# Convolution block, attention and a top-two mixture of experts on images

A Trainium2 kernel in raw Bass, and a series of changes to it. Each change is traced through the code, then its result is given.

Sixteen images run through a software pipeline of SLOTS_A = 25 slots, in which each engine's stream works on different images at fixed lags for convolution residual, normalisation, attention and routing. Every step increments a semaphore per stage and engine, and `wait_for` turns a step name and an image number into a count on it. The vector engine interleaves generators (`inverse_roots`, `route_top`, `route_choose`, `route_slots`) through `chains`, the pool queue scatters normalised rows by expert into `norm_rows`, and unfilled expert tiles are padded by DMA. The vector engine then builds a tile table, and a second phase loads tiles of 128 rows, runs the expert layers and adds the results into `out`. Buffers of the first phase give their SBUF bytes to those of the second, so semaphore counts also protect that reuse.

## The inputs

The reference program's inputs, by name, type and shape:

~~~text
x: float32 [16, 256, 14, 14]
L0_conv_w1: float32 [64, 256, 1, 1]
L0_conv_b1: float32 [64]
L0_conv_g1: float32 [64]
L0_conv_be1: float32 [64]
L0_conv_w2: float32 [64, 64, 3, 3]
L0_conv_b2: float32 [64]
L0_conv_g2: float32 [64]
L0_conv_be2: float32 [64]
L0_conv_w3: float32 [256, 64, 1, 1]
L0_conv_b3: float32 [256]
L0_conv_g3: float32 [256]
L0_conv_be3: float32 [256]
L0_conv_residual_scale: float32 [1]
L1_attn_w_qkv: float32 [256, 768]
L1_attn_w_out: float32 [256, 256]
L1_attn_b_out: float32 [256]
L1_ffn_gate_w: float32 [256, 8]
L1_ffn_gate_b: float32 [8]
L1_ffn_w1: float32 [8, 256, 1024]
L1_ffn_b1: float32 [8, 1024]
L1_ffn_w2: float32 [8, 1024, 256]
L1_ffn_b2: float32 [8, 256]
~~~

## The kernel

This version passes the check below. Parts that the changes do not touch are left out, as marked.

~~~python
from contextlib import ExitStack
import concourse.bass as bass
from concourse import mybir
F32 = mybir.dt.float32
I32 = mybir.dt.int32
FR = mybir.dt.float32r
U32 = mybir.dt.uint32
ALU = mybir.AluOpType
ACT = mybir.ActivationFunctionType
X = mybir.AxisListType.X
B, C, HW, SIDE = 16, 256, 196, 14
TOKENS = B * HW
MID = 64
HALF = HW // 2
TILES = B * 2
CHUNKS = 8
CW = 2 * HW
HEADS, DH = 16, 16
E, FF = 8, 1024
BN_EPS = LN_EPS = 1e-5
COLS = -(-TOKENS // 128) + 1
NONE = E * COLS
ROW = C + E + 1
SLOTS = (2 * TOKENS - E) // 128 + E
W1HI, W1LO, W2HI, W2LO = 0, 2 * FF, 4 * FF, 6 * FF
WSET = 8 * FF
BSET = FF + C
UNITS = 2 * E
UW = 2 * FF
EARLY = 2
LAG = {"in": 0, "norm": 1, "qkv": 2, "soft": 3, "ctx": 4, "out": 5, "norm2": 6}
STEPS = {
# ... lines 33 to 46 left out
ROUTE_LAG = 8
SLOTS_A = B + 9
RING = 8
XR, YS = 8, 4
SOON = 4
def after(stage, engine, name, i):
    steps = STEPS[stage][engine]
    return i * len(steps) + steps.index(name) + 1
def moe_block(nc, x, w1t, w2t, w3t, norms, res_scale, wqkv, wout, bout, gate_w, gate_b, ew1, ew2, eb, out):
    split_w = nc.dram_tensor("split_weights", [E, 128, 2, 2 * UW], F32, kind="Internal").ap()
    norm_rows = nc.dram_tensor("rows_by_expert", [128 * (NONE + 1), ROW], F32, kind="Internal").ap()
    ctx = ExitStack()
    with ctx:
        def sb(name, shape, dt=F32):
            return ctx.enter_context(nc.sbuf_tensor(name, shape, dt))
        def sem(name):
            return ctx.enter_context(nc.semaphore(name))
# ... lines 64 to 97 left out
        padrow = sb("padrow", [128, ROW])
        pad_at = sb("pad_at", [HALF, E], I32)
        cnti = sb("cnti", [128, 2, E], I32)
        ntl = sb("ntl", [128, 6, E])
        whole = sb("whole", [128, SOON, E])
        late = sb("late", [128, SOON])
        latei = sb("latei", [128, SOON], I32)
        lt = sb("lt", [128, E, E])
        big = sb("big", [128, 2, 64, E])
        iot = big[:, 0].rearrange("p a e -> p (a e)")[:, 0:64].bitcast(I32)
        tb = sb("tb", [128, 5, 64])
        tbi = sb("tbi", [128, 2, 64], I32)
        packed = sb("packed", [128, 2, SLOTS // 4])
# ... lines 111 to 120 left out
        with ExitStack() as scope:
            def mem(name, shape, dt=F32):
                return scope.enter_context(nc.sbuf_tensor(name, shape, dt))
# ... lines 124 to 130 left out
            w3s = mem("w3s", [128, C])
            w3h = mem("w3h", [128, C], FR)
            w3l = mem("w3l", [128, C], FR)
        with ExitStack() as scope:
            def mem(name, shape):
                return scope.enter_context(nc.sbuf_tensor(name, shape, F32))
            tc = mem("tc", [128, 2, 2, HW])
            xh = mem("xh", [HALF, 2, 2, C])
            qe = mem("qe", [HALF, 2, 2 * C])
            qn = mem("qn", [HALF, 2, 2 * C])
            ek = mem("ek", [128, 2, 2, HW])
            vT = mem("vT", [128, 3, 2, HW])
            ekt = mem("ekt", [HALF, 2, 2, C])
            cT = mem("cT", [128, 2, 2, 128])
            pr = mem("pr", [128, 2, 2, C])
            xT2 = mem("xT2", [128, 2, 2, HW])
            rows = mem("rows", [HALF, RING, 2, ROW])
        xr = sb("xr", [128, XR, ROW])
        xrTh = sb("xrTh", [128, 2, C], FR)
        xrTl = sb("xrTl", [128, 2, C], FR)
        hb = sb("hb", [128, 2, FF])
        hTh = sb("hTh", [128, 2, FF], FR)
        hTl = sb("hTl", [128, 2, FF], FR)
        yb = sb("yb", [128, 2, C])
        ys = sb("ys", [128, YS, C])
        ps = ctx.enter_context(nc.psum_tensor("ps", [128, 8, 512], F32))
# ... lines 157 to 171 left out
        s_cr = sem("conv_products_of_rest_kept")
        s_cs = sem("conv_products_summed")
        s_sp = sem("softplus_steps")
        S = {st: {en: sem(f"{st}_steps_of_{en}") for en in STEPS[st]} for st in STEPS}
        s_rows = [sem(f"rows_sent_to_experts{a}") for a in range(RING // 2)]
        s_tok = sem("token_numbers_written")
        s_ends = [sem(f"expert_ends_padded_by_{n}") for n in ("sync", "act")]
        s_res = sem("residual_written")
        s_padw = sem("padding_written")
        s_cntp = sem("counts_summed")
        s_tab = sem("table_steps")
        s_raw = [sem(f"matrix_loaded{a}") for a in range(2)]
        s_hi = sem("leading_part_made")
# ... lines 185 to 204 left out
        s_go = sem("adding_may_start")
        ps_chunk = lambda c, n=128: ps[0:n, c, 0:CW]
        block = ctx.enter_context(nc.Block())
        def wait_for(eng, stage, engine, name, i):
            if i >= 0:
                eng.wait_ge(S[stage][engine], after(stage, engine, name, i))
        def pad_ends(eng, which):
            eng.wait_ge(s_tab, 1)
            for e in range(which * E // 2, (which + 1) * E // 2):
                at = eng.value_load(pad_at[0:1, e:e + 1], min_val=0, max_val=128 * (NONE - 1))
                eng.dma_start(norm_rows[bass.ds(at, 128), :], padrow[:, :]).then_inc(s_ends[which], 16)
        @block.sync
        def _(sp):
            for q in range(4):
                for k in range(2):
                    sp.dma_start(img[:, 4 * q:4 * q + 4, k * HW:(k + 1) * HW],
                                 x[4 * q:4 * q + 4, k * 128:(k + 1) * 128, :].rearrange("b p n -> p b n")
                                 ).then_inc(s_x[q], 16)
            sp.dma_start(vecs[:, :, :, :], norms).then_inc(s_wc, 16)
            for h in range(2):
                part = slice(h * MID, (h + 1) * MID)
                sp.dma_start(w2s[part, :, :], w2t.rearrange("y x i o -> i (y x) o")).then_inc(s_wc, 16)
                sp.dma_start(w3s[part, :], w3t).then_inc(s_wc, 16)
            sp.dma_start(rs[:, 0:1], res_scale.rearrange("(a b) -> a b", a=1).to_broadcast([128, 1])).then_inc(s_wc, 16)
            def rest_made(u):
                if u < EARLY:
                    sp.wait_ge(s_lo, u + 1)
                else:
                    sp.wait_ge(s_lo_vec, u - EARLY + 1)
            def load_matrix(u):
                if u >= 2:
# ... lines 236 to 239 left out
            def store_parts(u):
                sp.wait_ge(s_hi, u + 1)
                rest_made(u)
                sp.dma_start(split_w[u // 2, :, u % 2, :],
                             wset[:, (u % 2) * 3 * UW + UW:(u % 2 + 1) * 3 * UW].bitcast(F32)).then_inc(s_split[u % 2], 16)
            load_matrix(0)
            load_matrix(1)
            sp.dma_start(wq[:, :, :], wqkv.rearrange("(k p) n -> p k n", p=128)).then_inc(s_wa, 16)
            sp.dma_start(wo[:, :, :], wout.rearrange("(k p) n -> p k n", p=128)).then_inc(s_wa, 16)
            sp.dma_start(gw[:, :, :], gate_w.rearrange("(k p) n -> p k n", p=128)).then_inc(s_wa, 16)
            for j in range(2):
                sp.dma_start(bo2[:, j, :], bout.rearrange("(a n) -> a n", a=1).to_broadcast([HALF, C])).then_inc(s_wa, 16)
            for j in range(4):
                sp.dma_start(gb[:, j, :], gate_b.rearrange("(a n) -> a n", a=1).to_broadcast([HALF, E])).then_inc(s_wa, 16)
            def load_expert(e, end=None):
                p, w = e % 2, WSET // WPARTS
                if e:
                    sp.wait_ge(s_w, LOAD_E * e)
                for n in range(WPARTS):
                    if end is not None and n == 0:
                        sp.wait_ge(s_hb, end * 2)
                    if end is not None and n == WPARTS // 2:
                        sp.wait_ge(s_y1, end)
                    sp.dma_start(wset[:, p * WSET + n * w:p * WSET + (n + 1) * w].bitcast(F32),
                                 split_w[e].rearrange("p m n -> p (m n)")[:, n * w:(n + 1) * w]).then_inc(s_w, 16)
                sp.dma_start(bset[:, p * BSET:(p + 1) * BSET],
                             eb[e:e + 1, :].to_broadcast([128, BSET])).then_inc(s_w, 16)
            sp.wait_ge(s_const, NCONST)
            sp.dma_start(norm_rows[128 * NONE:128 * (NONE + 1), :], padrow[:, :]).then_inc(s_padw, 16)
            sp.dma_start(out[TOKENS:TOKENS + 128, :], padrow[:, 0:C]).then_inc(s_padw, 16)
            def split_step(u):
                store_parts(u)
                if u + 2 < UNITS:
                    load_matrix(u + 2)
            for u in range(EARLY):
                split_step(u)
            for n in range(SLOTS_A):
# ... lines 277 to 279 left out
                if 0 <= i < B:
                    wait_for(sp, "out", "vec", "add", i)
                    sp.dma_start(out[i * HW:(i + 1) * HW, :].rearrange("(j p) d -> p j d", p=HALF),
                                 img[0:HALF, i, 0:2 * C].rearrange("p (j d) -> p j d", j=2)).then_inc(s_res, 16)
                if n == UNITS - EARLY:
                    for a in range(2):
                        sp.wait_ge(s_split[a], 16 * UNITS // 2)
                    load_expert(0)
                if n == UNITS - EARLY + 2:
                    load_expert(1)
            pad_ends(sp, 0)
            sp.wait_ge(s_tab, TAB_STEPS)
            ends = [sp.value_load(last_tile[0:1, e - 2:e - 1], min_val=1, max_val=SLOTS) for e in range(2, E)]
            for e in range(2, E):
                load_expert(e, ends[e - 2])
        @block.gpsimd
        def _(pool):
# ... lines 297 to 325 left out
            assert count[0] == NCONST
            def split_rest(u):
                a = u % 2
                pool.wait_ge(s_hi, u + 1)
                pool.tensor_tensor(part_lo[a], raw[a], part_hi[a].bitcast(F32), ALU.subtract).then_inc(s_lo, 1)
# ... lines 331 to 337 left out
            def norm_bias(i):
                wait_for(pool, "norm", "act", "norm1", i)
                t = img[0:HALF, i, 0:2 * C]
                pool.tensor_tensor(t, t, bo2[:, :, :].rearrange("p j d -> p (j d)"), ALU.add).then_inc(S["norm"]["pool"], 1)
            def soft_q(i):
                p = i % 2
                wait_for(pool, "soft", "vec", "qrec", i)
                wait_for(pool, "ctx", "pe", "ctx", i - 2)
                pool.tensor_tensor(qn[:, p, :].rearrange("p (g d) -> p g d", d=DH),
                                   qe[:, p, :].rearrange("p (g d) -> p g d", d=DH),
                                   qr[:, p, 2, :].unsqueeze(2).to_broadcast([HALF, 2 * HEADS, DH]),
                                   ALU.mult).then_inc(S["soft"]["pool"], 1)
            def send_rows(g, j):
                at = 2 * g % RING + j
                if j == 0:
                    wait_for(pool, "route", "vec", "scale", g)
                    wait_for(pool, "norm2", "act", "norm1", 2 * g + 1)
                    pool.tensor_copy(rows[:, at:at + 2, :, C + E:ROW].bitcast(I32).rearrange("p i j r -> p (i j r)"),
                                     tokid_i[:, 4 * g:4 * g + 4]).then_inc(s_tok, 1)
                    pool.wait_ge(s_tok, g + 1)
                    wait_for(pool, "route", "vec", "slots", g)
                for h in range(2):
                    for k in range(2):
                        t = 2 * j + h
                        pool.indirect_dma_start(norm_rows, bass.IndirectOffsetOnAxis(slot[:, g % 2, k, t:t + 1], 0),
                                                rows[:, at, h, :], None).then_inc(s_rows[g % (RING // 2)], 16)
            pool.wait_ge(s_wa, 9 * 16)
            for n in range(SLOTS_A):
                if 0 <= n - LAG["norm"] < B:
                    norm_bias(n - LAG["norm"])
                if 0 <= n - LAG["soft"] < B:
                    soft_q(n - LAG["soft"])
                if n >= ROUTE_LAG + 2:
                    send_rows((n - ROUTE_LAG - 2) // 2, n % 2)
            send_rows(B // 2 - 1, 1)
            pool.wait_ge(s_res, 16 * B)
            pool.wait_ge(s_padw, 32)
            def add_rows(i, r):
                pool.wait_ge(s_y, i + 1)
                if not isinstance(i, int) or i >= 1:
                    pool.wait_ge(s_add, i * 16)
                pool.sem_inc(s_go, 1)
                pool.indirect_dma_start(out, bass.IndirectOffsetOnAxis(xr[:, r % XR, C + E:ROW].bitcast(U32), 0), ys[:, r % YS, :], None,
                                        compute_op=ALU.add).then_inc(s_add, 16)
# ... lines 382 to 386 left out
        def _(act):
            def split_leading(u):
                a = u % 2
                act.wait_ge(s_raw[a], 16 * (u // 2 + 1))
                if u >= 2:
                    act.wait_ge(s_split[a], 16 * (u // 2))
                act.copy(part_hi[a], raw[a]).then_inc(s_hi, 1)
# ... lines 394 to 428 left out
                p = i % 2
                for k in range(2):
                    wait_for(act, "in", "vec", f"mix{k}", i)
                    act.activation(tc[:, p, k, :], tc[:, p, k, :], ACT.Relu,
                                   bias=coef[:, 2, 1, k:k + 1]).then_inc(S["in"]["act"], 1)
            def in_keep(i):
                wait_for(act, "in", "pe", "turn", i)
                act.copy(img[0:HALF, i, 0:2 * C], psT[0:HALF, :]).then_inc(S["in"]["act"], 1)
            def normalise(stage, which, i, n, out):
                act.wait_ge(S["root"]["vec"], n * len(STEPS["root"]["vec"]))
                for j in range(2):
                    act.activation(out[j], img[0:HALF, i, j * C:(j + 1) * C], ACT.Identity,
                                   scale=sm[:, n % 2, 1, which, j:j + 1],
                                   bias=sm[:, n % 2, 3, which, j:j + 1]).then_inc(S[stage]["act"], 1)
            def norm_norm(i, n):
                wait_for(act, "norm", "pe", "xT", i - 2)
                normalise("norm", 0, i, n, [xh[:, i % 2, j, :] for j in range(2)])
            def norm2_norm(i, n):
                if i >= RING:
                    g = (i - RING) // 2
                    act.wait_ge(s_rows[g % (RING // 2)], 128 * (g // (RING // 2) + 1))
                normalise("norm2", 1, i, n, [rows[:, i % RING, j, 0:C] for j in range(2)])
            def norm_xT(i):
                wait_for(act, "norm", "pe", "xT", i)
                wait_for(act, "qkv", "pe", "k", i - 2)
                act.copy(xT[:, i % 2, :, :].rearrange("p k n -> p (k n)"), psX[:, 0:CW]).then_inc(S["norm"]["act"], 1)
            def soft_v(i):
                wait_for(act, "qkv", "pe", "v", i)
# ... lines 457 to 467 left out
            def soft_kT(i):
                p = i % 2
                wait_for(act, "soft", "pe", "kT", i)
                wait_for(act, "ctx", "pe", "ctx", i - 2)
                act.copy(ekt[:, p, :, :].rearrange("p j d -> p (j d)"), psE[0:HALF, :]).then_inc(S["soft"]["act"], 1)
            def ctx_proj(i):
                wait_for(act, "ctx", "pe", "proj", i)
                wait_for(act, "out", "pe", "out", i - 2)
                act.copy(pr[:, i % 2, :, :].rearrange("p k d -> p (k d)"), psE[:, :]).then_inc(S["ctx"]["act"], 1)
            def norm2_xT(i):
                wait_for(act, "norm2", "pe", "xT", i)
                wait_for(act, "norm2", "pe", "logits", i - 2)
                act.copy(xT2[:, i % 2, :, :].rearrange("p k n -> p (k n)"), psL[:, 0:CW]).then_inc(S["norm2"]["act"], 1)
            def route_exp(g):
                wait_for(act, "route", "vec", "sub", g)
                act.activation(rt[:, 0], rt[:, 0], ACT.Exp).then_inc(S["route"]["act"], 1)
            for n in range(SLOTS_A):
                for stage, do in (("soft", soft_v), ("soft", soft_exps), ("in", in_relu),
                                  ("soft", soft_kT), ("norm2", lambda i: norm2_norm(i, n)),
                                  ("norm", lambda i: norm_norm(i, n)), ("in", in_keep), ("ctx", ctx_proj)):
                    if 0 <= n - LAG[stage] < B:
                        do(n - LAG[stage])
                if n >= ROUTE_LAG and n % 2 == 0 and (n - ROUTE_LAG) // 2 < B // 2:
                    route_exp((n - ROUTE_LAG) // 2)
                if n + EARLY < UNITS:
                    split_leading(n + EARLY)
                for stage, do in (("norm", norm_xT), ("norm2", norm2_xT)):
                    if 0 <= n - LAG[stage] < B:
                        do(n - LAG[stage])
            act.activation(rs[:, 2:3], rs[:, 1:2], ACT.Gelu)
            pad_ends(act, 1)
            act.wait_ge(s_tab, TAB_ROWS)
            for a in range(RING // 2 - 1):
                act.wait_ge(s_rows[a], 128 * len(range(a, B // 2, RING // 2)))
            act.wait_ge(s_padw, 32)
            for a in range(2):
                act.wait_ge(s_ends[a], 16 * E // 2)
            blocks = norm_rows.rearrange("(c p) r -> c p r", p=128)
            def load_rows(i, r):
                column = act.value_load(tbi[0:1, 1, bass.ds(i, 1)], min_val=0, max_val=NONE)
                if i <= SOON:
                    act.wait_ge(s_rows[RING // 2 - 1], 256 if i == SOON else
                                act.value_load(latei[0:1, i:i + 1], min_val=128, max_val=256))
                if not isinstance(i, int) or i >= XR:
                    act.wait_ge(s_go, i - XR + 2 + YS)
                act.dma_start(xr[:, r % XR, :], blocks[bass.ds(column, 1), :, :].rearrange("c p r -> (c p) r")
                              ).then_inc(s_xr[r % XR], 16)
            def turned(i, p):
                act.wait_ge(s_eT, i + 1)
# ... lines 517 to 542 left out
        def _(pe):
# ... lines 544 to 561 left out
            for c in range(CHUNKS):
                for h in range(2):
                    n = 2 * c + h
                    pe.wait_ge(s_ca, CHUNKS + n + 1 if n < 8 else 2 * CHUNKS + n - 7)
                    pe.wait_ge(s_pl, CHUNKS + c + 1)
                    for k, w in enumerate((w3h, w3l)):
# ... lines 568 to 571 left out
            pe.wait_ge(s_const, NCONST)
            pe.wait_ge(s_ca, 4 * CHUNKS)
            def in_turn(i):
                p = i % 2
                wait_for(pe, "in", "act", "relu1", i)
                wait_for(pe, "in", "act", "keep", i - 1)
                for j in range(2):
                    for k in range(2):
                        last = pe.transpose(psT[0:HALF, j * C + k * 128:j * C + (k + 1) * 128],
                                            tc[:, p, k, j * HALF:(j + 1) * HALF], ident[:, :])
                last.then_inc(S["in"]["pe"], 1)
            def norm_xT(i):
                p = i % 2
                wait_for(pe, "norm", "act", "norm1", i)
                wait_for(pe, "norm", "act", "xT", i - 1)
                if i > ROUTE_LAG and i % 2:
                    wait_for(pe, "route", "vec", "pos", (i - ROUTE_LAG) // 2)
                for k in range(2):
                    for j in range(2):
                        last = pe.transpose(psX[:, k * HW + j * HALF:k * HW + (j + 1) * HALF],
                                            xh[:, p, j, k * 128:(k + 1) * 128], ident[0:HALF, 0:HALF])
                last.then_inc(S["norm"]["pe"], 1)
            def qkv_q(i):
                p = i % 2
                wait_for(pe, "norm", "act", "xT", i)
                wait_for(pe, "soft", "vec", "qsub", i - 1)
                for j in range(2):
# ... lines 599 to 602 left out
            def qkv_kv(i, dst, off, free):
                p = i % 2
                wait_for(pe, "norm", "act", "xT", i)
                wait_for(pe, "soft", "act", free, i - 1)
                for h in range(2):
# ... lines 608 to 611 left out
            def soft_kT(i):
                p = i % 2
                wait_for(pe, "soft", "act", "kexp1", i)
                wait_for(pe, "ctx", "act", "proj", i - 2)
                for j in range(2):
                    for h in range(2):
# ... lines 618 to 703 left out
            def expert_of(i):
                return pe.value_load(tbi[0:1, 0, bass.ds(i, 1)], min_val=0, max_val=E - 1)
# ... lines 706 to 755 left out
        def _(dve):
            V, I = nc.vector, s_sp
# ... lines 758 to 765 left out
            def coefficients(m, parts, halves, mult=None):
                P, H = slice(0, parts), slice(0, halves)
# ... lines 768 to 833 left out
            def fill():
                for one in chains:
                    next(one, None)
            def in_mix(i):
                p = i % 2
                wait_for(dve, "in", "pe", "turn", i - 2)
                for k in range(2):
                    V.scalar_tensor_tensor(out=tc[:, p, k, :], in0=img[:, i, (2 + k) * HW:(3 + k) * HW],
                                           scalar=coef[:, 2, 0, k:k + 1], in1=img[:, i, k * HW:(k + 1) * HW],
                                           op0=ALU.mult, op1=ALU.add).then_inc(S["in"]["vec"], 1)
                    fill()
            def stats(stage, which, i, n):
                p = n % 2
                for j in range(2):
                    V.bn_stats(stt[:, which, p, j, :], img[0:HALF, i, j * C:(j + 1) * C]).then_inc(S[stage]["vec"], 1)
                    fill()
                for j in range(2):
                    wait_for(dve, stage, "vec", f"stat{j}", i)
                    V.bn_aggr(mv[:, which, p, j, :], stt[:, which, p, j, :]).then_inc(S[stage]["vec"], 1)
                fill()
                wait_for(dve, stage, "vec", "agg1", i)
            def inverse_roots(n, lo, hi):
                def root(ins):
                    ins.then_inc(S["root"]["vec"], 1)
                    r[0] += 1
                W, q = slice(lo, hi), n % 2
                v, y, t, m = (sm[:, q, a, W, :] for a in range(4))
                if n >= 3:
                    wait_for(dve, "norm", "act", "norm1", min(n - 3, B - 1))
                    wait_for(dve, "norm2", "act", "norm1", n - 2 - LAG["norm2"])
                root(V.tensor_scalar(v, mv[:, W, q, :, 1], LN_EPS, None, ALU.add))
                yield
                dve.wait_ge(S["root"]["vec"], r[0])
                root(V.tensor_scalar(y.bitcast(I32), v.bitcast(I32), 1, -1, ALU.logical_shift_right, ALU.bitwise_xor))
                yield
                dve.wait_ge(S["root"]["vec"], r[0])
                root(V.tensor_scalar(y.bitcast(I32), y.bitcast(I32), MAGIC, None, ALU.add))
                for _ in range(3):
                    yield
                    dve.wait_ge(S["root"]["vec"], r[0])
                    root(V.tensor_tensor(t, y, y, ALU.mult))
                    yield
                    dve.wait_ge(S["root"]["vec"], r[0])
                    root(V.scalar_tensor_tensor(out=t, in0=t, scalar=-0.5, in1=v, op0=ALU.mult, op1=ALU.mult))
                    yield
                    dve.wait_ge(S["root"]["vec"], r[0])
                    root(V.scalar_tensor_tensor(out=y, in0=t, scalar=1.5, in1=y, op0=ALU.add, op1=ALU.mult))
                yield
                dve.wait_ge(S["root"]["vec"], r[0])
                root(V.scalar_tensor_tensor(out=m, in0=mv[:, W, q, :, 0], scalar=-1.0, in1=y,
                                            op0=ALU.mult, op1=ALU.mult))
# ... lines 885 to 900 left out
            def soft_sums(i):
                p = i % 2
                wait_for(dve, "soft", "act", "qexp", i)
                V.tensor_reduce(qr[:, p, 1, :], qe[:, p, :].rearrange("p (g d) -> p g d", d=DH), X,
                                ALU.add).then_inc(S["soft"]["vec"], 1)
                fill()
                wait_for(dve, "soft", "vec", "qsum", i)
                V.reciprocal(qr[:, p, 2, :], qr[:, p, 1, :]).then_inc(S["soft"]["vec"], 1)
                fill()
                V.reciprocal(kx[:, p, 2, :], kx[:, p, 1, :]).then_inc(S["soft"]["vec"], 1)
# ... lines 911 to 923 left out
            def split_rest(u):
                a = u % 2
                dve.wait_ge(s_hi, u + 1)
                V.tensor_tensor(part_lo[a], raw[a], part_hi[a].bitcast(F32), ALU.subtract).then_inc(s_lo_vec, 1)
# ... lines 928 to 938 left out
            def route_choose(g):
                v = rv[:, g % 2]
                wait_for(dve, "norm2", "pe", "logits", 2 * g + 1)
                sig = step("bias", g)
                V.tensor_tensor(L, psL[0:HALF, CW:CW + 32].rearrange("p (t e) -> p t e", e=E), gb[:, :, :],
                                ALU.add).then_inc(*sig)
                yield
                sig = step("max", g, "bias")
                V.tensor_reduce(v[:, 0, :], L, X, ALU.max).then_inc(*sig)
                yield
                sig = step("sub", g, "max")
                V.tensor_tensor(L, L, over(v[:, 0, :]), ALU.subtract).then_inc(*sig)
            def route_top(g):
                v = rv[:, g % 2]
                wait_for(dve, "route", "act", "exp", g)
                sig = step("sum", g)
                V.tensor_reduce(v[:, 1, :], L, X, ALU.add).then_inc(*sig)
                yield
                for t in range(4):
                    sig = step(f"top{t}", g)
                    V.max(top[:, t, :], L[:, t, :]).then_inc(*sig)
                yield
                for t in range(4):
                    sig = step(f"at{t}", g, "top3" if t == 0 else None)
                    V.max_index(topi[:, t, :], top[:, t, :], L[:, t, :]).then_inc(*sig)
                yield
                sig = step("atf", g, "at3")
                V.tensor_copy(topf[:, :, :], topi[:, :, 0:2].rearrange("p t k -> p k t")).then_inc(*sig)
                sig = step("den", g)
                V.scalar_tensor_tensor(out=v[:, 3, :], in0=v[:, 1, :], scalar=1e-9, in1=top[:, :, 0],
                                       op0=ALU.mult, op1=ALU.add).then_inc(*sig)
                yield
                sig = step("den2", g, "den")
                V.tensor_tensor(v[:, 3, :], v[:, 3, :], top[:, :, 1], ALU.add).then_inc(*sig)
                sig = step("ones", g)
                V.tensor_tensor(ones2, expert_id[:, :, :].unsqueeze(1).to_broadcast([HALF, 2, 4, E]),
                                topf[:, :, :].unsqueeze(3).to_broadcast([HALF, 2, 4, E]), ALU.is_equal).then_inc(*sig)
                yield
                sig = step("denr", g, "den2")
                V.reciprocal(v[:, 4, :], v[:, 3, :]).then_inc(*sig)
                wait_for(dve, "route", "pe", "rank", g - 1)
                sig = step("both", g, "ones")
                V.tensor_tensor(both, rt[:, 2], rt[:, 3], ALU.add).then_inc(*sig)
                yield
                sig = step("count", g, "both")
                V.tensor_reduce(v[:, 5:7, :].rearrange("p a t -> p (a t)"), both.rearrange("p t e -> p e t"), X,
                                ALU.add).then_inc(*sig)
                sig = step("comb", g)
                V.tensor_tensor(comb, L, both, ALU.mult).then_inc(*sig)
                yield
                sig = step("run", g, "count")
                V.tensor_tensor(run[:, (g + 1) % 2, :], run[:, g % 2, :], v[:, 5:7, :].rearrange("p a t -> p (a t)"),
                                ALU.add).then_inc(*sig)
                rw = rows[:, (2 * g) % RING:(2 * g) % RING + 2, :, :].rearrange("p i j r -> p (i j) r")
                sig = step("scale", g, "comb")
                V.tensor_tensor(rw[:, :, C:C + E], comb, over(v[:, 4, :]), ALU.mult).then_inc(*sig)
            def route_slots(g):
                v = rv[:, g % 2]
                wait_for(dve, "route", "pe", "rank", g)
                sig = step("pos", g)
                V.tensor_tensor(pos, psX[0:HALF, CW:CW + 32].rearrange("p (t e) -> p t e", e=E),
                                expert_row[:, :, :], ALU.add).then_inc(*sig)
                yield
                sig = step("prods", g, "pos")
                V.tensor_tensor(rt[:, 7:9], pos.unsqueeze(1).to_broadcast([HALF, 2, 4, E]), ones2,
                                ALU.mult).then_inc(*sig)
                yield
                sig = step("sums", g, "prods")
                V.tensor_reduce(v[:, 5:7, :], rt[:, 7:9], X, ALU.add).then_inc(*sig)
                yield
                if g >= 2:
                    dve.wait_ge(s_rows[(g - 2) % (RING // 2)], 128 * ((g - 2) // (RING // 2) + 1))
                sig = step("slots", g, "sums")
                V.tensor_copy(slot[:, g % 2], v[:, 5:7, :]).then_inc(*sig)
            tab = [0]
            def link(ins):
                ins.then_inc(s_tab, 1)
                tab[0] += 1
            def tile_table():
# ... lines 1018 to 1021 left out
                yield
                dve.wait_ge(s_tab, tab[0])
                link(V.tensor_scalar(cnti[:, :, :], cnti[:, :, :], 7, None, ALU.logical_shift_right))
                yield
                dve.wait_ge(s_tab, tab[0])
                link(V.tensor_scalar(ntl[:, 0, :], cnti[:, 0, :], 1.0, None, ALU.max))
                link(V.tensor_copy(ntl[:, 2, :], cnti[:, 1, :]))
                yield
                dve.wait_ge(s_tab, tab[0])
                link(V.tensor_tensor(big[:, 0, 0:E, :], lt[:, :, :], ntl[:, 0, :].unsqueeze(1).to_broadcast([128, E, E]), ALU.mult))
                link(V.tensor_scalar(ntl[:, 3, :], ntl[:, 0, :], -1.0, float(COLS), ALU.mult, ALU.add))
                link(V.tensor_tensor(ntl[:, 4, :], ntl[:, 2, :], ntl[:, 0, :], ALU.subtract))
                yield
                dve.wait_ge(s_tab, tab[0])
                link(V.tensor_reduce(ntl[:, 1, :], big[:, 0, 0:E, :], X, ALU.add))
                yield
                dve.wait_ge(s_tab, tab[0])
                link(V.tensor_tensor(big[:, 0], iotf[:, 0:64].unsqueeze(2).to_broadcast([128, 64, E]),
                                     ntl[:, 1, :].unsqueeze(1).to_broadcast([128, 64, E]), ALU.is_ge))
                link(V.tensor_tensor(ntl[:, 5, :], ntl[:, 1, :], ntl[:, 4, :], ALU.add))
                yield
                dve.wait_ge(s_tab, tab[0])
                link(V.tensor_tensor(big[:, 1], big[:, 0], ntl[:, 3, :].unsqueeze(1).to_broadcast([128, 64, E]), ALU.mult))
                link(V.tensor_tensor(whole[:, :, :], iotf[:, 0:SOON].unsqueeze(2).to_broadcast([128, SOON, E]),
                                     ntl[:, 5, :].unsqueeze(1).to_broadcast([128, SOON, E]), ALU.is_ge))
                yield
                dve.wait_ge(s_tab, tab[0])
                link(V.tensor_reduce(tb[:, 2, :], big[:, 1], X, ALU.add))
                link(V.tensor_tensor(whole[:, :, :], whole[:, :, :], big[:, 0, 0:SOON, :], ALU.subtract))
                yield
                dve.wait_ge(s_tab, tab[0])
                link(V.tensor_tensor(tb[:, 3, :], iotf[:, 0:64], tb[:, 2, :], ALU.add))
                link(V.tensor_reduce(late[:, :], whole[:, :, :], X, ALU.add))
                yield
                dve.wait_ge(s_tab, tab[0])
                link(V.tensor_scalar(tbi[:, 1, :], tb[:, 3, :], float(NONE), None, ALU.min))
                link(V.tensor_scalar(latei[:, :], late[:, :], 128.0, 128.0, ALU.mult, ALU.add))
                assert tab[0] == TAB_ROWS, tab[0]
                yield
                dve.wait_ge(s_tab, tab[0])
                link(V.tensor_reduce(tb[:, 1, :], big[:, 0], X, ALU.add))
                link(V.tensor_copy(last_tile[:, :], ntl[:, 1, :]))
                yield
                dve.wait_ge(s_tab, tab[0])
                link(V.tensor_scalar(tb[:, 4, :], tb[:, 1, :], float(E - 1), None, ALU.min))
                yield
                dve.wait_ge(s_tab, tab[0])
                link(V.tensor_copy(tbi[:, 0, :], tb[:, 4, :]))
                link(V.tensor_copy(tb[:, 0, 2:SLOTS + 2], tb[:, 4, 0:SLOTS]))
                yield
                dve.wait_ge(s_tab, tab[0])
                t5 = tb[:, 0, 0:SLOTS + 4].rearrange("p (g t) -> p g t", t=4)
                N4 = SLOTS // 4
                link(V.tensor_copy(packed[:, 0, 1:N4], t5[:, 1:N4, 0]))
                yield
                dve.wait_ge(s_tab, tab[0])
                for n in range(1, 6):
                    src = t5[:, 1:N4, n] if n < 4 else t5[:, 2:N4 + 1, n - 4]
                    link(V.scalar_tensor_tensor(out=packed[:, n % 2, 1:N4], in0=src, scalar=float(8 ** n),
                                                in1=packed[:, (n + 1) % 2, 1:N4], op0=ALU.mult, op1=ALU.add))
                    yield
                    dve.wait_ge(s_tab, tab[0])
                link(V.tensor_copy(packedi[:, 1:N4], packed[:, 1, 1:N4]))
                yield
                dve.wait_ge(s_tab, tab[0])
                link(V.tensor_tensor(is_expert, tb[:, 4, :].unsqueeze(2).to_broadcast([128, 64, E]),
                                     iotf[:, 0:E].unsqueeze(1).to_broadcast([128, 64, E]), ALU.is_equal))
                yield
                dve.wait_ge(s_tab, tab[0])
            for n in range(SLOTS_A):
                i = {stage: n - LAG[stage] for stage in LAG}
                on = {stage: 0 <= i[stage] < B for stage in LAG}
                g = (n - ROUTE_LAG) // 2
                pair = 0 <= g < B // 2
                if n % 2 == 1 and pair:
                    chains[1] = route_top(g)
                if on["norm"]:
                    wait_for(dve, "in", "act", "keep", i["norm"])
                    stats("norm", 0, i["norm"], n)
                if on["norm2"]:
                    wait_for(dve, "out", "vec", "add", i["norm2"])
                    stats("norm2", 1, i["norm2"], n)
                if on["norm"] or on["norm2"]:
                    chains[0] = inverse_roots(n, 0 if on["norm"] else 1, 2 if on["norm2"] else 1)
                    fill()
                if on["soft"]:
                    soft_maxes(i["soft"])
                if on["out"]:
                    out_add(i["out"])
                    fill()
                if on["in"]:
                    in_mix(i["in"])
                if EARLY <= n - 1 + EARLY < UNITS:
                    split_rest(n - 1 + EARLY)
                if n % 2 == 0 and g >= 1:
                    chains[1] = route_slots(g - 1)
                for _ in chains[0]:
                    next(chains[1], None)
                if on["ctx"]:
                    ctx_ctx(i["ctx"])
                    fill()
                if n % 2 == 0 and pair:
                    for _ in chains[1]:
                        pass
                    chains[1] = route_choose(g)
                    fill()
                if on["soft"]:
                    soft_sums(i["soft"])
                if n == SLOTS_A - 1:
                    chains[0] = tile_table()
                for _ in chains[1]:
                    next(chains[0], None)
            for _ in chains[0]:
# ... lines 1135 to 1151 left out
            def bias_hidden(i, p, e):
                off = (e & 1) * BSET
                for h in range(2):
                    dve.wait_ge(s_h, 2 * i + h + 1)
                    V.tensor_tensor(hb[:, p, h * 512:(h + 1) * 512], ps[:, 1 + h, :],
                                    bset[:, bass.ds(off + h * 512, 512)], ALU.add).then_inc(s_hb, 1)
            def finish(i, p, b, e):
                off = (e & 1) * BSET
                dve.wait_ge(s_yp, i + 1)
                V.tensor_tensor(yb[:, p, :], ps[:, 5, 0:C], bset[:, bass.ds(off + FF, C)], ALU.add).then_inc(s_y1, 1)
                if not isinstance(i, int) or i >= 2:
                    dve.wait_ge(s_go, i + 2)
                dve.wait_ge(s_y1, i + 1)
                dve.wait_ge(s_meta, i + 1)
                V.tensor_scalar(ys[:, b % YS, :], yb[:, p, :], meta[:, p:p + 1], None, ALU.mult).then_inc(s_y, 1)
            def keep_row_ends(i, p, b, late):
                dve.wait_ge(s_xr[b], (i // XR + 1) * 16 if isinstance(i, int) else late)
# ... lines 1169 to 1172 left out
                V.tensor_tensor(wsel[:, :], xr[:, b, C:C + E],
                                is_expert[:, bass.ds(i, 1), :].rearrange("p a e -> p (a e)"), ALU.mult).then_inc(s_ws, 1)
                dve.wait_ge(s_ws, i + 1)
                V.tensor_reduce(meta[:, p:p + 1], wsel[:, :], X, ALU.add).then_inc(s_meta, 1)
            def vec_slot(m, b, before=None, e=None, now=None, late=None):
                st, p = isinstance(m, int), b % 2
                if before is None:
# ... lines 1180 to 1199 left out
            vec_slot(SLOTS + 1, 1)
NCONST = 25
WPARTS = 4
LOAD_E = 16 * (WPARTS + 1)
NCW = 6
MAGIC = 0x5F3759DF + 1
TAB_ROWS = 20
TAB_STEPS = 33
_NAMES = ["x", "w1t", "w2t", "w3t", "norms", "res_scale", "wqkv", "wout", "bout", "gate_w", "gate_b", "ew1", "ew2", "eb"]
def kernel(x, L0_conv_w1, L0_conv_b1, L0_conv_g1, L0_conv_be1, L0_conv_w2, L0_conv_b2, L0_conv_g2, L0_conv_be2,
           L0_conv_w3, L0_conv_b3, L0_conv_g3, L0_conv_be3, L0_conv_residual_scale, L1_attn_w_qkv, L1_attn_w_out,
           L1_attn_b_out, L1_ffn_gate_w, L1_ffn_gate_b, L1_ffn_w1, L1_ffn_b1, L1_ffn_w2, L1_ffn_b2):
    import numpy as np
    import concourse.bacc as bacc
    from concourse.bass_utils import run_bass_kernel_spmd
    vectors = [[L0_conv_b1, L0_conv_g1, L0_conv_be1], [L0_conv_b2, L0_conv_g2, L0_conv_be2],
               [L0_conv_b3, L0_conv_g3, L0_conv_be3]]
    norms = np.zeros((128, 3, 3, 2), np.float32)
    for n, v in enumerate(vectors[0]):
        norms[0:MID, 0, n, 0] = norms[MID:128, 0, n, 0] = np.asarray(v)
        norms[0:MID, 1, n, 0] = norms[MID:128, 1, n, 0] = np.asarray(vectors[1][n])
    for n, v in enumerate(vectors[2]):
        norms[:, 2, n, :] = np.asarray(v).reshape(2, 128).T
    values = [
        np.asarray(x).reshape(B, C, HW),
        np.asarray(L0_conv_w1).reshape(MID, C).T,
        np.asarray(L0_conv_w2).transpose(2, 3, 1, 0),
        np.asarray(L0_conv_w3).reshape(C, MID).T, norms,
        L0_conv_residual_scale, L1_attn_w_qkv, L1_attn_w_out, L1_attn_b_out,
        L1_ffn_gate_w, L1_ffn_gate_b, L1_ffn_w1, L1_ffn_w2,
        np.concatenate([np.asarray(L1_ffn_b1), np.asarray(L1_ffn_b2)], axis=1),
    ]
    nc = bacc.Bacc("TRN2", target_bir_lowering=False, num_devices=1)
    arrays, args = {}, []
    for name, value in zip(_NAMES, values):
        a = np.ascontiguousarray(value)
        arrays[f"in_{name}"] = a
        args.append(nc.dram_tensor(f"in_{name}", a.shape, mybir.dt.from_np(a.dtype), kind="ExternalInput").ap())
    args.append(nc.dram_tensor("out_0", (TOKENS + 128, C), F32, kind="ExternalOutput").ap())
    moe_block(nc, *args)
    r = run_bass_kernel_spmd(nc, [arrays], core_ids=[0])
    tokens = np.asarray(r.results[0]["out_0"])[:TOKENS]
    return np.ascontiguousarray(tokens.reshape(B, HW, C).transpose(0, 2, 1)).reshape(B, C, SIDE, SIDE)
~~~

## The check

Each version is built for the chip and then run in the instruction-level simulator with its race detector on. The run must end, and the outputs must be finite and agree with the reference within bounds. A version can fail by a data race (a PSUM bank conflict among them), a semaphore race, a deadlock, NaN or inf, wrong values, a read of memory that it has not written, or a refusal by the build. The simulator fills memory that was never written with NaN and refuses most reads of bytes that still belong to an earlier tile.

## Change 1, to the kernel above

~~~diff
--- before.py
+++ after.py
@@ -101,7 +101,7 @@
         ntl = sb("ntl", [128, 6, E])
         whole = sb("whole", [128, SOON, E])
         late = sb("late", [128, SOON])
-        latei = sb("latei", [128, SOON], I32)
+        latei = sb("latei", [128, 2, SOON], I32)
         lt = sb("lt", [128, E, E])
         big = sb("big", [128, 2, 64, E])
         iot = big[:, 0].rearrange("p a e -> p (a e)")[:, 0:64].bitcast(I32)
@@ -175,7 +175,7 @@
         S = {st: {en: sem(f"{st}_steps_of_{en}") for en in STEPS[st]} for st in STEPS}
         s_rows = [sem(f"rows_sent_to_experts{a}") for a in range(RING // 2)]
         s_tok = sem("token_numbers_written")
-        s_ends = [sem(f"expert_ends_padded_by_{n}") for n in ("sync", "act")]
+        s_ends = sem("expert_ends_padded")
         s_res = sem("residual_written")
         s_padw = sem("padding_written")
         s_cntp = sem("counts_summed")
@@ -208,11 +208,6 @@
         def wait_for(eng, stage, engine, name, i):
             if i >= 0:
                 eng.wait_ge(S[stage][engine], after(stage, engine, name, i))
-        def pad_ends(eng, which):
-            eng.wait_ge(s_tab, 1)
-            for e in range(which * E // 2, (which + 1) * E // 2):
-                at = eng.value_load(pad_at[0:1, e:e + 1], min_val=0, max_val=128 * (NONE - 1))
-                eng.dma_start(norm_rows[bass.ds(at, 128), :], padrow[:, :]).then_inc(s_ends[which], 16)
         @block.sync
         def _(sp):
             for q in range(4):
@@ -265,7 +260,7 @@
                 sp.dma_start(bset[:, p * BSET:(p + 1) * BSET],
                              eb[e:e + 1, :].to_broadcast([128, BSET])).then_inc(s_w, 16)
             sp.wait_ge(s_const, NCONST)
-            sp.dma_start(norm_rows[128 * NONE:128 * (NONE + 1), :], padrow[:, :]).then_inc(s_padw, 16)
+            sp.dma_start(norm_rows[128 * NONE:128 * (NONE + 1), :], padrow[:, :]).then_inc(s_ends, 16)
             sp.dma_start(out[TOKENS:TOKENS + 128, :], padrow[:, 0:C]).then_inc(s_padw, 16)
             def split_step(u):
                 store_parts(u)
@@ -287,7 +282,11 @@
                     load_expert(0)
                 if n == UNITS - EARLY + 2:
                     load_expert(1)
-            pad_ends(sp, 0)
+            sp.wait_ge(s_ends, 16)
+            sp.wait_ge(s_tab, 1)
+            for e in range(E):
+                at = sp.value_load(pad_at[0:1, e:e + 1], min_val=0, max_val=128 * (NONE - 1))
+                sp.dma_start(norm_rows[bass.ds(at, 128), :], padrow[:, :]).then_inc(s_ends, 16)
             sp.wait_ge(s_tab, TAB_STEPS)
             ends = [sp.value_load(last_tile[0:1, e - 2:e - 1], min_val=1, max_val=SLOTS) for e in range(2, E)]
             for e in range(2, E):
@@ -371,7 +370,7 @@
                     send_rows((n - ROUTE_LAG - 2) // 2, n % 2)
             send_rows(B // 2 - 1, 1)
             pool.wait_ge(s_res, 16 * B)
-            pool.wait_ge(s_padw, 32)
+            pool.wait_ge(s_padw, 16)
             def add_rows(i, r):
                 pool.wait_ge(s_y, i + 1)
                 if not isinstance(i, int) or i >= 1:
@@ -495,19 +494,21 @@
                     if 0 <= n - LAG[stage] < B:
                         do(n - LAG[stage])
             act.activation(rs[:, 2:3], rs[:, 1:2], ACT.Gelu)
-            pad_ends(act, 1)
             act.wait_ge(s_tab, TAB_ROWS)
             for a in range(RING // 2 - 1):
                 act.wait_ge(s_rows[a], 128 * len(range(a, B // 2, RING // 2)))
-            act.wait_ge(s_padw, 32)
-            for a in range(2):
-                act.wait_ge(s_ends[a], 16 * E // 2)
+            act.wait_ge(s_padw, 16)
             blocks = norm_rows.rearrange("(c p) r -> c p r", p=128)
             def load_rows(i, r):
                 column = act.value_load(tbi[0:1, 1, bass.ds(i, 1)], min_val=0, max_val=NONE)
-                if i <= SOON:
-                    act.wait_ge(s_rows[RING // 2 - 1], 256 if i == SOON else
-                                act.value_load(latei[0:1, i:i + 1], min_val=128, max_val=256))
+                if i < SOON:
+                    last, ends = (act.value_load(latei[0:1, k, i:i + 1], min_val=m, max_val=16 * E + m)
+                                  for k, m in enumerate((128, 16)))
+                    act.wait_ge(s_rows[RING // 2 - 1], last)
+                    act.wait_ge(s_ends, ends)
+                if i == SOON:
+                    act.wait_ge(s_rows[RING // 2 - 1], 256)
+                    act.wait_ge(s_ends, 16 + 16 * E)
                 if not isinstance(i, int) or i >= XR:
                     act.wait_ge(s_go, i - XR + 2 + YS)
                 act.dma_start(xr[:, r % XR, :], blocks[bass.ds(column, 1), :, :].rearrange("c p r -> (c p) r")
@@ -1055,7 +1056,8 @@
                 yield
                 dve.wait_ge(s_tab, tab[0])
                 link(V.tensor_scalar(tbi[:, 1, :], tb[:, 3, :], float(NONE), None, ALU.min))
-                link(V.tensor_scalar(latei[:, :], late[:, :], 128.0, 128.0, ALU.mult, ALU.add))
+                link(V.tensor_scalar(latei[:, 0, :], late[:, :], 128.0, 128.0, ALU.mult, ALU.add))
+                link(V.tensor_scalar(latei[:, 1, :], late[:, :], 16.0 * E, 16.0, ALU.mult, ALU.add))
                 assert tab[0] == TAB_ROWS, tab[0]
                 yield
                 dve.wait_ge(s_tab, tab[0])
@@ -1111,8 +1113,6 @@
                     fill()
                 if on["in"]:
                     in_mix(i["in"])
-                if EARLY <= n - 1 + EARLY < UNITS:
-                    split_rest(n - 1 + EARLY)
                 if n % 2 == 0 and g >= 1:
                     chains[1] = route_slots(g - 1)
                 for _ in chains[0]:
@@ -1125,6 +1125,8 @@
                         pass
                     chains[1] = route_choose(g)
                     fill()
+                if EARLY <= n - 1 + EARLY < UNITS:
+                    split_rest(n - 1 + EARLY)
                 if on["soft"]:
                     soft_sums(i["soft"])
                 if n == SLOTS_A - 1:
@@ -1203,8 +1205,8 @@
 LOAD_E = 16 * (WPARTS + 1)
 NCW = 6
 MAGIC = 0x5F3759DF + 1
-TAB_ROWS = 20
-TAB_STEPS = 33
+TAB_ROWS = 21
+TAB_STEPS = 34
 _NAMES = ["x", "w1t", "w2t", "w3t", "norms", "res_scale", "wqkv", "wout", "bout", "gate_w", "gate_b", "ew1", "ew2", "eb"]
 def kernel(x, L0_conv_w1, L0_conv_b1, L0_conv_g1, L0_conv_be1, L0_conv_w2, L0_conv_b2, L0_conv_g2, L0_conv_be2,
            L0_conv_w3, L0_conv_b3, L0_conv_g3, L0_conv_be3, L0_conv_residual_scale, L1_attn_w_qkv, L1_attn_w_out,
~~~

All end paddings move to the sync queue under one s_ends semaphore, early load_rows slots wait for counts held in latei, and split_rest runs later in each vector slot. Two things are to be checked: whether a tile loaded at s_ends of 16 is untouched by paddings still in flight, and whether the later split_rest leaves no cycle among s_hi, s_lo_vec and s_split.

`sp.wait_ge(s_ends, 16)` stands between the padding of tile NONE and the eight others, so only that first DMA can bring `s_ends` to 16; the rest bring it to 144. Link 21 writes `late * 128 + 16`, hence 16 or 144. `late` is 0 for a slot below `ntl[:, 5, :]`, among an expert's full tiles by the second count. The kernel already loads such a tile at `s_rows[3]` of 128, without group 7, so it holds token rows of earlier groups. These are never sent again, so a padding over them would lose tokens; `pad_at` is unchanged and avoids them. Late slots and slot 4 wait for 256 and 144.

In vector slot n `split_rest(n + 1)` needs `split_leading(n + 1)` of activation slot n-1. That copy needs the store of unit n-1, whose rest was made in vector slot n-2. The work now ahead of it looks back too: `route_choose` needs logits of image n-7, `ctx_ctx` works on image n-4, `inverse_roots` needs `norm1` of image n-3. On the activation engine the new rest is first needed by `split_leading(n + 3)` in slot n+1, through the sync queue's store and load. Each wait named here leads back to an earlier slot or an earlier image, so no cycle forms.

Verdict: it passes the check.

Result: the version passed the check.

## Change 2, on top of change 1

~~~diff
--- before.py
+++ after.py
@@ -431,7 +431,7 @@
                     act.activation(tc[:, p, k, :], tc[:, p, k, :], ACT.Relu,
                                    bias=coef[:, 2, 1, k:k + 1]).then_inc(S["in"]["act"], 1)
             def in_keep(i):
-                wait_for(act, "in", "pe", "turn", i)
+                wait_for(act, "norm", "vec", "stat1", i)
                 act.copy(img[0:HALF, i, 0:2 * C], psT[0:HALF, :]).then_inc(S["in"]["act"], 1)
             def normalise(stage, which, i, n, out):
                 act.wait_ge(S["root"]["vec"], n * len(STEPS["root"]["vec"]))
@@ -441,6 +441,7 @@
                                    bias=sm[:, n % 2, 3, which, j:j + 1]).then_inc(S[stage]["act"], 1)
             def norm_norm(i, n):
                 wait_for(act, "norm", "pe", "xT", i - 2)
+                wait_for(act, "in", "act", "keep", i)
                 normalise("norm", 0, i, n, [xh[:, i % 2, j, :] for j in range(2)])
             def norm2_norm(i, n):
                 if i >= RING:
@@ -483,14 +484,14 @@
             for n in range(SLOTS_A):
                 for stage, do in (("soft", soft_v), ("soft", soft_exps), ("in", in_relu),
                                   ("soft", soft_kT), ("norm2", lambda i: norm2_norm(i, n)),
-                                  ("norm", lambda i: norm_norm(i, n)), ("in", in_keep), ("ctx", ctx_proj)):
+                                  ("norm", lambda i: norm_norm(i, n)), ("ctx", ctx_proj)):
                     if 0 <= n - LAG[stage] < B:
                         do(n - LAG[stage])
                 if n >= ROUTE_LAG and n % 2 == 0 and (n - ROUTE_LAG) // 2 < B // 2:
                     route_exp((n - ROUTE_LAG) // 2)
                 if n + EARLY < UNITS:
                     split_leading(n + EARLY)
-                for stage, do in (("norm", norm_xT), ("norm2", norm2_xT)):
+                for stage, do in (("norm", norm_xT), ("norm2", norm2_xT), ("in", in_keep)):
                     if 0 <= n - LAG[stage] < B:
                         do(n - LAG[stage])
             act.activation(rs[:, 2:3], rs[:, 1:2], ACT.Gelu)
@@ -576,6 +577,7 @@
                 p = i % 2
                 wait_for(pe, "in", "act", "relu1", i)
                 wait_for(pe, "in", "act", "keep", i - 1)
+                wait_for(pe, "norm", "vec", "stat1", i - 1)
                 for j in range(2):
                     for k in range(2):
                         last = pe.transpose(psT[0:HALF, j * C + k * 128:j * C + (k + 1) * 128],
@@ -843,10 +845,10 @@
                                            scalar=coef[:, 2, 0, k:k + 1], in1=img[:, i, k * HW:(k + 1) * HW],
                                            op0=ALU.mult, op1=ALU.add).then_inc(S["in"]["vec"], 1)
                     fill()
-            def stats(stage, which, i, n):
+            def stats(stage, which, i, n, source):
                 p = n % 2
                 for j in range(2):
-                    V.bn_stats(stt[:, which, p, j, :], img[0:HALF, i, j * C:(j + 1) * C]).then_inc(S[stage]["vec"], 1)
+                    V.bn_stats(stt[:, which, p, j, :], source[:, j * C:(j + 1) * C]).then_inc(S[stage]["vec"], 1)
                     fill()
                 for j in range(2):
                     wait_for(dve, stage, "vec", f"stat{j}", i)
@@ -1098,11 +1100,11 @@
                 if n % 2 == 1 and pair:
                     chains[1] = route_top(g)
                 if on["norm"]:
-                    wait_for(dve, "in", "act", "keep", i["norm"])
-                    stats("norm", 0, i["norm"], n)
+                    wait_for(dve, "in", "pe", "turn", i["norm"])
+                    stats("norm", 0, i["norm"], n, psT[0:HALF, :])
                 if on["norm2"]:
                     wait_for(dve, "out", "vec", "add", i["norm2"])
-                    stats("norm2", 1, i["norm2"], n)
+                    stats("norm2", 1, i["norm2"], n, img[0:HALF, i["norm2"], :])
                 if on["norm"] or on["norm2"]:
                     chains[0] = inverse_roots(n, 0 if on["norm"] else 1, 2 if on["norm2"] else 1)
                     fill()
@@ -1113,6 +1115,8 @@
                     fill()
                 if on["in"]:
                     in_mix(i["in"])
+                if EARLY <= n - 1 + EARLY < UNITS:
+                    split_rest(n - 1 + EARLY)
                 if n % 2 == 0 and g >= 1:
                     chains[1] = route_slots(g - 1)
                 for _ in chains[0]:
@@ -1125,8 +1129,6 @@
                         pass
                     chains[1] = route_choose(g)
                     fill()
-                if EARLY <= n - 1 + EARLY < UNITS:
-                    split_rest(n - 1 + EARLY)
                 if on["soft"]:
                     soft_sums(i["soft"])
                 if n == SLOTS_A - 1:
~~~

The first normalisation takes its statistics from psT, in_keep moves to the end of the slot behind stat1, and split_rest returns to its earlier place. Two things are to be checked: whether the vector engine can reach stat1 of image i while the activation engine waits in in_keep(i), and whether in_turn overwrites psT only after both bn_stats and the copy have read it.

`stat1` of image i is the second bn_stats in vector slot i+1. To get there the vector engine ends slot i: `soft_sums(i - 3)` needs `qexp` from activation slot i, `split_rest(i + 1)` needs the leading part made in slot i-1, and `route_choose` needs logits of image i-7. In slot i+1 it waits for `turn` of i, which needs `relu1` of i, `keep` of i-1 and `stat1` of i-1. Between the two bn_stats `fill()` may enter `route_top`, which waits for `exp` from activation slot i. `in_keep(i)` is the last call of that slot, so each of these activation steps is issued ahead of it and stat1 is reached.

`in_turn(i)` waits for both `keep` and `stat1` of i-1, so psT is overwritten only after the copy and both statistics. `in_keep` waits for stat1, which also keeps ScalarE and VectorE from reading one PSUM bank at the same time. `norm_norm` now names `keep` itself, since the first normalisation's stats no longer reads img. Each image still increments in the order two Relus, then keep, so the counts hold.

Verdict: it passes the check.

Result: the version passed the check.

## Change 3, to the kernel above

~~~diff
--- before.py
+++ after.py
@@ -101,7 +101,7 @@
         ntl = sb("ntl", [128, 6, E])
         whole = sb("whole", [128, SOON, E])
         late = sb("late", [128, SOON])
-        latei = sb("latei", [128, SOON], I32)
+        latei = sb("latei", [128, 2, SOON], I32)
         lt = sb("lt", [128, E, E])
         big = sb("big", [128, 2, 64, E])
         iot = big[:, 0].rearrange("p a e -> p (a e)")[:, 0:64].bitcast(I32)
@@ -134,6 +134,7 @@
         with ExitStack() as scope:
             def mem(name, shape):
                 return scope.enter_context(nc.sbuf_tensor(name, shape, F32))
+            rows = mem("rows", [HALF, RING, 2, ROW])
             tc = mem("tc", [128, 2, 2, HW])
             xh = mem("xh", [HALF, 2, 2, C])
             qe = mem("qe", [HALF, 2, 2 * C])
@@ -144,7 +145,6 @@
             cT = mem("cT", [128, 2, 2, 128])
             pr = mem("pr", [128, 2, 2, C])
             xT2 = mem("xT2", [128, 2, 2, HW])
-            rows = mem("rows", [HALF, RING, 2, ROW])
         xr = sb("xr", [128, XR, ROW])
         xrTh = sb("xrTh", [128, 2, C], FR)
         xrTl = sb("xrTl", [128, 2, C], FR)
@@ -500,14 +500,23 @@
             for a in range(RING // 2 - 1):
                 act.wait_ge(s_rows[a], 128 * len(range(a, B // 2, RING // 2)))
             act.wait_ge(s_padw, 32)
-            for a in range(2):
-                act.wait_ge(s_ends[a], 16 * E // 2)
+            def all_rows():
+                act.wait_ge(s_rows[RING // 2 - 1], 256)
+                for a in range(2):
+                    act.wait_ge(s_ends[a], 16 * E // 2)
+            def rows_of(i):
+                return (act.value_load(latei[0:1, 0, i:i + 1], min_val=128, max_val=256),
+                        act.value_load(latei[0:1, 1, i:i + 1], min_val=16, max_val=8 * E))
             blocks = norm_rows.rearrange("(c p) r -> c p r", p=128)
             def load_rows(i, r):
                 column = act.value_load(tbi[0:1, 1, bass.ds(i, 1)], min_val=0, max_val=NONE)
-                if i <= SOON:
-                    act.wait_ge(s_rows[RING // 2 - 1], 256 if i == SOON else
-                                act.value_load(latei[0:1, i:i + 1], min_val=128, max_val=256))
+                if i < SOON:
+                    last, pads = rows_of(i)
+                    act.wait_ge(s_rows[RING // 2 - 1], last)
+                    for a in range(2):
+                        act.wait_ge(s_ends[a], pads)
+                if i == SOON:
+                    all_rows()
                 if not isinstance(i, int) or i >= XR:
                     act.wait_ge(s_go, i - XR + 2 + YS)
                 act.dma_start(xr[:, r % XR, :], blocks[bass.ds(column, 1), :, :].rearrange("c p r -> (c p) r")
@@ -1055,7 +1064,8 @@
                 yield
                 dve.wait_ge(s_tab, tab[0])
                 link(V.tensor_scalar(tbi[:, 1, :], tb[:, 3, :], float(NONE), None, ALU.min))
-                link(V.tensor_scalar(latei[:, :], late[:, :], 128.0, 128.0, ALU.mult, ALU.add))
+                link(V.tensor_scalar(latei[:, 0, :], late[:, :], 128.0, 128.0, ALU.mult, ALU.add))
+                link(V.tensor_scalar(latei[:, 1, :], late[:, :], 8.0 * E - 16.0, 16.0, ALU.mult, ALU.add))
                 assert tab[0] == TAB_ROWS, tab[0]
                 yield
                 dve.wait_ge(s_tab, tab[0])
@@ -1203,8 +1213,8 @@
 LOAD_E = 16 * (WPARTS + 1)
 NCW = 6
 MAGIC = 0x5F3759DF + 1
-TAB_ROWS = 20
-TAB_STEPS = 33
+TAB_ROWS = 21
+TAB_STEPS = 34
 _NAMES = ["x", "w1t", "w2t", "w3t", "norms", "res_scale", "wqkv", "wout", "bout", "gate_w", "gate_b", "ew1", "ew2", "eb"]
 def kernel(x, L0_conv_w1, L0_conv_b1, L0_conv_g1, L0_conv_be1, L0_conv_w2, L0_conv_b2, L0_conv_g2, L0_conv_be2,
            L0_conv_w3, L0_conv_b3, L0_conv_g3, L0_conv_be3, L0_conv_residual_scale, L1_attn_w_qkv, L1_attn_w_out,
~~~

The buffer rows moves to the front of its scope, and early load_rows slots wait for s_rows and s_ends values from latei instead of for all paddings. Two things are to be checked: whether hb and other later buffers over the bytes of rows are written only after send_rows' last DMAs have read them, and whether s_ends[a] at 16 proves what those slots need.

`rows` holds 8 × 2 × 265 = 4240 floats per partition and now starts where `xr` starts. `xr` takes 2120 of them, ring entries 0 to 3; `xrTh` and `xrTl` reach 3144, and `hb` follows over entries 6 and 7 (3180 to 4240), which groups 3 and 7 send. `s_rows[0]` to `s_rows[2]` at 256 cover entries 0 to 5. A slot with `late` 0 waits for `s_rows[3]` at 128, group 3's total, so this wait does not prove group 7's reads done before `hb` is written. In the printed lines that is a second fault, met later: a slot's `hb` follows its tile load, and that load follows the slot's wait on `s_ends`.

`pad_ends(sp, 0)` issues four DMAs, each adding 16 to `s_ends[0]`, with no wait between them. `latei[:, 1, :]` is `late * 48 + 16`, so a slot with late 0 waits for 16. The Trainium skill's DMA page says completion is not FIFO per issuing engine. The first padding, the fourth, or parts of several can make 16, so the wait names none: a semaphore race. A late-0 tile is full of token rows that paddings avoid, so this wait alone breaks only the simulator's rule.

Verdict: it fails with a semaphore race.

Result: the version failed with a semaphore race.

~~~text
SemaphoreRace: Activation (I-1873) waits for semaphore $148 expert_ends_padded_by_sync >= 16, which can be met by SP (I-215) (incremented it to 16) and also by SP (I-257) (incremented it to 64): on hardware the wait may pass after either.
~~~

## Change 4, on top of change 2

~~~diff
--- before.py
+++ after.py
@@ -441,7 +441,6 @@
                                    bias=sm[:, n % 2, 3, which, j:j + 1]).then_inc(S[stage]["act"], 1)
             def norm_norm(i, n):
                 wait_for(act, "norm", "pe", "xT", i - 2)
-                wait_for(act, "in", "act", "keep", i)
                 normalise("norm", 0, i, n, [xh[:, i % 2, j, :] for j in range(2)])
             def norm2_norm(i, n):
                 if i >= RING:
@@ -484,14 +483,17 @@
             for n in range(SLOTS_A):
                 for stage, do in (("soft", soft_v), ("soft", soft_exps), ("in", in_relu),
                                   ("soft", soft_kT), ("norm2", lambda i: norm2_norm(i, n)),
-                                  ("norm", lambda i: norm_norm(i, n)), ("ctx", ctx_proj)):
+                                  ("norm", lambda i: norm_norm(i, n)), ("in", in_keep), ("ctx", ctx_proj)):
                     if 0 <= n - LAG[stage] < B:
                         do(n - LAG[stage])
                 if n >= ROUTE_LAG and n % 2 == 0 and (n - ROUTE_LAG) // 2 < B // 2:
                     route_exp((n - ROUTE_LAG) // 2)
+                for stage, do in (("in", in_keep), ("ctx", ctx_proj)):
+                    if 0 <= n - LAG[stage] < B:
+                        do(n - LAG[stage])
                 if n + EARLY < UNITS:
                     split_leading(n + EARLY)
-                for stage, do in (("norm", norm_xT), ("norm2", norm2_xT), ("in", in_keep)):
+                for stage, do in (("norm", norm_xT), ("norm2", norm2_xT)):
                     if 0 <= n - LAG[stage] < B:
                         do(n - LAG[stage])
             act.activation(rs[:, 2:3], rs[:, 1:2], ACT.Gelu)
~~~

The wait for keep leaves norm_norm, in_keep joins the first stage list, a second loop calling in_keep and ctx_proj follows route_exp, and in_keep leaves the last list. Two things are to be checked: whether increments of S["in"]["act"] and S["ctx"]["act"] per image match what after() counts, and whether in_keep's wait for stat1 can be met before route_exp has run.

`in_relu` increments `S["in"]["act"]` twice per image and `in_keep` once, three steps for `after()`. `in_keep` now stands in the first list and again in the loop after `route_exp`, so an image adds four; `ctx_proj` likewise adds two for one. In slot 0 both calls of `in_keep(0)` copy psT into `img[0:HALF, 0, 0:2 * C]`, and both wait only for `stat1` of image 0. That count follows `turn`, which follows `relu1`: it proves the activation engine's work through the second Relu, not the first copy. The second write of img therefore has no wait that orders it behind the first, a data race.

On a chip the repeated copy of image 0 would write the same values, but the extra count would harm: five, the count for `relu1` of image 1, is reached at that image's first Relu, so `in_turn(1)` can start early.

The place in the first list, ahead of `route_exp`, fails too, in slot 8. `in_keep(8)` waits for stat1; vector slot 9 enters `route_top(0)` by `fill()` after the first bn_stats and waits for `exp`; `route_exp(0)` stands behind in_keep(8). That circle lies eight slots after the race.

Verdict: it fails with a data race.

Result: the version failed with a data race.

~~~text
RaceCondition: Single-core race (core 0)
WRITE(img) without proper synchronization with prior op WRITE(img) which is Activation instruction #51, but this WRITE is only synchronized with Activation instructions through #50.
Prior Instruction I-1248 : ACT TensorCopy wait:S[norm_steps_of_vec]>=2 out=[dt.float32@img_set:[[12544, 98], [1, 512]]] in=[dt.float32@ps_set:[[4096, 98], [1, 512]]]  update:S[in_steps_of_act]++1
Current Instruction I-1250 : ACT TensorCopy wait:S[norm_steps_of_vec]>=2 out=[dt.float32@img_set:[[12544, 98], [1, 512]]] in=[dt.float32@ps_set:[[4096, 98], [1, 512]]]  update:S[in_steps_of_act]++1
~~~

## Change 5, on top of change 2

~~~diff
--- before.py
+++ after.py
@@ -370,7 +370,7 @@
                     send_rows((n - ROUTE_LAG - 2) // 2, n % 2)
             send_rows(B // 2 - 1, 1)
             pool.wait_ge(s_res, 16 * B)
-            pool.wait_ge(s_padw, 16)
+            pool.wait_ge(s_padw, 32)
             def add_rows(i, r):
                 pool.wait_ge(s_y, i + 1)
                 if not isinstance(i, int) or i >= 1:
@@ -431,7 +431,7 @@
                     act.activation(tc[:, p, k, :], tc[:, p, k, :], ACT.Relu,
                                    bias=coef[:, 2, 1, k:k + 1]).then_inc(S["in"]["act"], 1)
             def in_keep(i):
-                wait_for(act, "norm", "vec", "stat1", i)
+                wait_for(act, "in", "pe", "turn", i)
                 act.copy(img[0:HALF, i, 0:2 * C], psT[0:HALF, :]).then_inc(S["in"]["act"], 1)
             def normalise(stage, which, i, n, out):
                 act.wait_ge(S["root"]["vec"], n * len(STEPS["root"]["vec"]))
@@ -441,7 +441,6 @@
                                    bias=sm[:, n % 2, 3, which, j:j + 1]).then_inc(S[stage]["act"], 1)
             def norm_norm(i, n):
                 wait_for(act, "norm", "pe", "xT", i - 2)
-                wait_for(act, "in", "act", "keep", i)
                 normalise("norm", 0, i, n, [xh[:, i % 2, j, :] for j in range(2)])
             def norm2_norm(i, n):
                 if i >= RING:
@@ -484,14 +483,17 @@
             for n in range(SLOTS_A):
                 for stage, do in (("soft", soft_v), ("soft", soft_exps), ("in", in_relu),
                                   ("soft", soft_kT), ("norm2", lambda i: norm2_norm(i, n)),
-                                  ("norm", lambda i: norm_norm(i, n)), ("ctx", ctx_proj)):
+                                  ("norm", lambda i: norm_norm(i, n))):
                     if 0 <= n - LAG[stage] < B:
                         do(n - LAG[stage])
                 if n >= ROUTE_LAG and n % 2 == 0 and (n - ROUTE_LAG) // 2 < B // 2:
                     route_exp((n - ROUTE_LAG) // 2)
+                for stage, do in (("in", in_keep), ("ctx", ctx_proj)):
+                    if 0 <= n - LAG[stage] < B:
+                        do(n - LAG[stage])
                 if n + EARLY < UNITS:
                     split_leading(n + EARLY)
-                for stage, do in (("norm", norm_xT), ("norm2", norm2_xT), ("in", in_keep)):
+                for stage, do in (("norm", norm_xT), ("norm2", norm2_xT)):
                     if 0 <= n - LAG[stage] < B:
                         do(n - LAG[stage])
             act.activation(rs[:, 2:3], rs[:, 1:2], ACT.Gelu)
~~~

The pool's s_padw wait rises to 32, in_keep waits for turn instead of stat1, norm_norm loses its wait for keep, and in_keep and ctx_proj move after route_exp. Two things are to be checked: whether the DMAs that increment s_padw bring it to 32, and whether norm_norm's read of img is still ordered after in_keep's write now that stats reads psT.

In the version it starts from, the padding of tile NONE increments `s_ends`, and of the two printed paddings only the one of `out` increments `s_padw`, by 16. `pool.wait_ge(s_padw, 32)` asks for twice that, so the pool queue would park ahead of `add_rows`. It stands after the pool's slot loop and all sends, so another fault comes first.

`norm_norm(n - 1)` waits for the roots of vector slot n. Up to n = 14 these follow `split_rest(n + 1)` and with it `split_leading(n + 1)`, issued after `in_keep(n - 1)`. From n = 5 to 16 `soft_kT` needs `kT`, which needs `proj` of image n-5, made after that same in_keep. The read of img is ordered.

What is not ordered is psT. `in_keep(i)` and the two bn_stats of image i both wait for `turn` of i, and in_keep no longer waits for `stat1`. For image 0 the copy and both bn_stats read one bank on partitions 0 to 97 with nothing between them. The Trainium skill's PSUM page counts two engines reading one bank and quadrant as a collision, which on a chip can corrupt the data.

Verdict: it fails with a data race.

Result: the version failed with a data race.

~~~text
PsumBankConflict: PSUM bank conflict (core 0): Activation READ(ps) and the earlier DVE READ(ps) both use PSUM bank 0, partitions 0-31, and nothing orders them: the earlier instruction is DVE instruction #135 and engine Activation is only synchronized with DVE instructions through #133. Two engines may not access one 2048-byte PSUM bank within the same 32-partition quadrant at the same time, reads included and whether or not their bytes overlap (here partitions 0-97 on DVE and 0-97 on Activation): the bank is one single-ported RAM per partition and the hardware does not arbitrate. On trn2 the NEFF runs to completion and NRT reports TRAINIUM_NC_ERROR_TYPE_PSUM_COLLISION (NRT_EXEC_COMPLETED_WITH_ERR, code 1004), a colliding read can return corrupted data and a colliding Activation or DVE write is mostly dropped; measured for every pairing of a PE write, an Activation read or write and a DVE read or write in one block, clean across quadrants and across banks. Order the two with a semaphore wait, or put them on different banks. (neuron-cc's scheduler fences such pairs, in a pass concourse does not run; Tile serializes the accesses to each PSUM bank.)
[cut]
~~~
